# A change to a kernel

A Trainium2 kernel in raw Bass. Each change is traced through the code before it is run; then its result is given, and at the end why.

## The inputs

The reference program's inputs, by name, type and shape:

~~~text
x: float32 [1024, 512]
src: int32 [17408]
dst: int32 [17408]
L0_gnn_W_rel1: float32 [512, 512]
L0_gnn_b_rel1: float32 [512]
L0_gnn_W_root1: float32 [512, 512]
L0_gnn_W_lin1: float32 [512, 512]
L0_gnn_b_lin1: float32 [512]
L0_gnn_W_rel2: float32 [512, 512]
L0_gnn_b_rel2: float32 [512]
L0_gnn_W_root2: float32 [512, 512]
L0_gnn_W_lin2: float32 [512, 512]
L0_gnn_b_lin2: float32 [512]
L0_mix_ln1_s: float32 [2, 512]
L0_mix_ln1_b: float32 [2, 512]
L0_mix_Wq: float32 [2, 512, 512]
L0_mix_bq: float32 [2, 512]
L0_mix_Wk: float32 [2, 512, 512]
L0_mix_bk: float32 [2, 512]
L0_mix_Wv: float32 [2, 512, 512]
L0_mix_bv: float32 [2, 512]
L0_mix_Wo: float32 [2, 512, 512]
L0_mix_bo: float32 [2, 512]
L0_mix_proj: float32 [2, 256, 64]
L0_mix_ln2_s: float32 [2, 512]
L0_mix_ln2_b: float32 [2, 512]
L0_mix_W1: float32 [2, 512, 2048]
L0_mix_b1: float32 [2, 2048]
L0_mix_W2: float32 [2, 2048, 512]
L0_mix_b2: float32 [2, 512]
L0_ffn_router_w: float32 [512, 8]
L0_ffn_w1: float32 [8, 512, 32]
L0_ffn_b1: float32 [8, 32]
L0_ffn_w2: float32 [8, 32, 512]
L0_ffn_b2: float32 [8, 512]
L0_ffn_gamma: float32 [8, 512]
L0_ffn_beta: float32 [8, 512]
~~~

## The kernel

This version passes the check below. Parts that the changes do not touch are left out, as marked.

~~~python
import concourse.bass as bass
from concourse import mybir
from contextlib import ExitStack
N, D, P = 1024, 512, 128
NT, KT = N // P, D // P
H = 2
NH, DH, M = 8, 64, 256
MT = M // P
E_TOT = 2 * 8192 + 1024
EC = E_TOT // P
GC = 4
EG = EC // GC
EXP, EF = 8, 32
SET = 32
FC = 4
LAYERS = 2
EPS_LN, EPS_MOE, EPS_K = 1e-5, 1e-6, 1e-4
DN = float(DH) ** -0.25
SLOTS, PIECES = 4, 2
MIX_SLOTS = 4 + 2 * FC
GNN_SLOTS = 4
HELPED = 2
N_SLOTS = LAYERS * MIX_SLOTS + LAYERS * GNN_SLOTS
BANKS = 4
f32, f32r = mybir.dt.float32, mybir.dt.float32r
bf16, f16, i32, u32 = mybir.dt.bfloat16, mybir.dt.float16, mybir.dt.int32, mybir.dt.uint32
RMAX = bass.bass_isa.ReduceOp.max
ALU, ACT, AX = mybir.AluOpType, mybir.ActivationFunctionType, mybir.AxisListType
def numbered(names):
    return {name: i for i, name in enumerate(names)}
STEPS = NH // 2 * (NT // 2)
def by_halves(product):
    return [(*product, m, h) for h in range(H) for m in range(KT)]
def normed_product(turned, product):
    blocks = by_halves(product)
    turns = [[(turned, h, k) for k in range(KT)] for h in range(H)]
    return turns[0] + blocks[:KT - 1] + turns[1] + blocks[KT - 1:]
F0_ORDER = normed_product("n2", ("f", 0))
N1_ORDER = [("n1", h, k) for h in range(H) for k in range(KT)]
QK_ORDER = by_halves(("k",)) + by_halves(("q",))
MIX_A = numbered(
# ... lines 42 to 47 left out
def attention_order():
    for g in range(STEPS + 2):
        pair, s = divmod(g, NT // 2)
        if s == 0 and g < STEPS:
            yield "ctx", pair
            if pair + 1 < NH // 2:
                yield "ddk", pair + 1
        if g < STEPS:
            yield "ddq", g
        if 1 <= g <= STEPS:
            yield "tr", g - 1
        if g >= 2:
            yield "at", g - 2
def ddk_jobs(pair):
    return [("ddk", pair, s, j) for s in range(NT // 2) for j in range(2)]
def ring_v_attention():
    for what, g in attention_order():
        if what == "ddk":
            yield from ddk_jobs(g)
        elif what != "ddq":
            yield from ((what, g, j) for j in range(2))
FFN_ORDER = [("f", 0), ("f", 1), ("g", 0), ("f", 2), ("g", 1), ("f", 3), ("g", 2), ("g", 3)]
MIX_V = numbered(
    [("v", t) for t in range(NT)]
    + [("norm", 0), ("turned", 0), ("norm", 1)]
    + ddk_jobs(0)
    + [("turned", 1), ("norm", 2), ("turned", 2), ("norm", 3), ("turned", 3)]
    + list(ring_v_attention())
    + [("wo", t) for t in range(NT)]
    + [("g", c, t) for c in range(FC) for t in range(NT)]
)
NA, NV = len(MIX_A), len(MIX_V)
assert NA % BANKS == 0 and NV % BANKS == 0
MIX_SPLIT = numbered([n for n in MIX_A if n[0] in ("n1", "o", "n2", "f")])
NS = len(MIX_SPLIT)
MIX_W = numbered(["q", "v", "k", "o"] + FFN_ORDER)
def expert_order():
    for step in range(NT + NT // 2):
        if step < NT:
            yield from (("z", q, step) for q in range(2))
        if step >= NT // 2:
            yield from (("gamma", q, step - NT // 2) for q in range(2))
            yield "beta", step - NT // 2
EXPERT_V = numbered(
    ["logits"]
# ... lines 93 to 96 left out
def build(nc, x, ends_c, wstream, cols, rows, projt, gcols, b1col, small, w2, ident_c, headmask_c,
          repl_c, iota_c, group_c, iota8_c, high_c, lin_row_c, xt_d, out):
    ctx = ExitStack()
    with ctx:
        sem = lambda name: ctx.enter_context(nc.semaphore(name))
        sb = lambda name, shape, dt=f32: ctx.enter_context(nc.sbuf_tensor(name, shape, dt))
        ident = sb("ident", [P, P])
        iota8 = sb("iota8", [P, 2 * EXP])
        high_rows = sb("high_rows", [3 * SET, 2])
        headmask = sb("headmask", [P, KT, NH])
        headmask_r = sb("headmask_r", [P, KT, NH], f32r)
        proj_r = sb("proj_hi", [P, M], f32r), sb("proj_lo", [P, M], f32r)
        col_sb = sb("col_sb", [P, 40])
        gcol_sb = sb("gcol_sb", [P, LAYERS * 8])
        b1_sb = sb("b1_sb", [P, 2])
        ndiag = sb("ndiag", [P, 2, NT, NH])
        stats = sb("stats", [P, NT, 6])
        mv = sb("mv", [P, 2 * NT, 2])
        vare = sb("vare", [P, 2 * NT])
        rstd = sb("rstd", [P, 2 * NT])
        nhalf = sb("nhalf", [P, 2 * NT])
        kmax = sb("kmax", [P, NH // 2, 2, NT // 2])
        kmax1 = sb("kmax1", [P, NH // 2, 2])
        kall = sb("kall", [P, NH // 2, 2])
        nkall = sb("nkall", [P, NH // 2, 2])
        kbias = sb("kbias", [P, NH // 2, 2, NT])
        qmax = sb("qmax", [P, 2, 2, 2])
        qbias = sb("qbias", [P, 4, 2, 2])
# ... lines 125 to 135 left out
        KB = 1024
        offs, top = {}, (nc.sbuf_base + 31) // 32 * 32
        for name, size in [("slots", 64 * KB), ("stage", 8 * KB), ("xm", 16 * KB), ("ht", 32 * KB), ("q", 16 * KB),
                           ("k", 16 * KB), ("v", 16 * KB + 256), ("nat", 16 * KB), ("work", 8 * KB), ("rows", 6 * KB + 32),
                           ("ctx", 2 * KB + 32)]:
            offs[name] = top
            top += size
        assert top <= nc.sbuf_usable_end
        arena = sb("arena", [P, (top - offs["slots"]) // 4])
        at = lambda name, shape, dt, region, skip=0: nc.alloc_sbuf_tensor_at(name, shape, dt, offset=offs[region] + skip)
        Whi = at("w_hi", [P, SLOTS, KT, 512], f32r, "slots")
        Wlo = at("w_lo", [P, SLOTS, KT, 512], f32r, "slots", 32 * KB)
        stage = at("stage", [P, 2, 1024], f32, "stage")
        Xm = at("xm", [P, NT, D], f32, "xm")
        hT = at("ht_hi", [P, KT, N], f32r, "ht"), at("ht_lo", [P, KT, N], f32r, "ht", 16 * KB)
        kS = [at(f"k_stacked{j}", [P, NH // 2, N], f32r, region) for j, region in enumerate("qk")]
        qS = [at(f"q_stacked{j}", [P, NH // 2, N], f32r, "slots", 8 * KB + 32 * KB * j) for j in range(2)]
        V = at("v_sb", [P, NT, NH // 2, 2 * (DH + 1)], f32, "v")
        nat = at("nat", [P, NT, D], f32, "nat")
        nat1 = at("nat1", [P, NT, D], f32, "k")
        sq = at("sq", [P, 2, 512], f32, "work")
        sq_lo = at("sq_lo", [P, 2, 512], f32r, "work")
        sq_hi = at("sq_hi", [P, 2, 512], f32r, "work", 4 * KB)
        norm_rows = at("norm_rows", [NH, 512], f32, "ctx")
        expk = at("expk", [P, 2, NT, M], f32, "nat")
        work = at("work", [P, 4, 512], f32, "work")
        rows_sb = at("rows_sb", [P, 3, D], f32, "rows")
        vsum = at("vsum", [P, NH // 2, 2 * (DH + 1)], f32, "rows", 4 * KB)
        proj_sb = at("proj_sb", [P, M], f32, "ctx")
        ctx_sb = at("ctx_sb", [P, 2, 2, MT, DH + 1], f32, "ctx")
        fT = [(at("f0_hi", [P, KT, N], f32r, "q"), at("f0_lo", [P, KT, N], f32r, "k")),
              (at("f1_hi", [P, KT, N], f32r, "v"), at("f1_lo", [P, KT, N], f32r, "v", 16 * KB))]
        xt = at("xt_hi", [P, KT, N], f32r, "slots", 16 * KB), at("xt_lo", [P, KT, N], f32r, "slots", 48 * KB)
        x_again = at("x_again", [P, NT, D], f32, "q")
        adj = at("adj", [P, NT, N], f32, "q")
        Pr = at("p_hi", [P, NT, D], f32r, "v"), at("p_lo", [P, NT, D], f32r, "v", 16 * KB)
# ... lines 172 to 176 left out
        hot_src = at("hot_src", [P, GC, N], bf16, "work")
        iota = at("iota", [P, N], f16, "rows")
        hot_dst = at("hot_dst", [P, GC, P], bf16, "rows", 2 * KB)
        zeros = at("zeros", [P, P], bf16, "rows", 3 * KB)
        adj_nat = [at("adj_nat0", [P, 512], f32, "ctx"), at("adj_nat1", [P, 512], f32, "rows", 3 * KB + 256)]
        lin_row = at("lin_row", [P, D], f32, "rows")
        lin_sum = at("lin_sum", [P, 2, D], f32, "rows", 2 * KB)
        Xf = at("xf", [P, NT, D], f32, "k")
        h1 = at("h1", [P, 2, N], f32, "q")
# ... lines 186 to 206 left out
        gshift = at("gshift", [P, 2 * NT], f32, "work", 3392)
        router_r = at("router_r", [P, KT, 2 * EXP], f32r, "ctx")
        ut = [at("ut0", [P, 2, D], f32, "work", 4 * KB), at("ut1", [P, 2, D], f32, "q", 8 * KB)]
        weighted = [at(f"weighted{n}", [P, 2, D], f32, "v", 20 * KB + 256 + 4 * KB * n) for n in range(2)]
        psA = ctx.enter_context(nc.psum_tensor("ps_a", [P, BANKS, 512], f32))
        psV = ctx.enter_context(nc.psum_tensor("ps_v", [P, BANKS, 512], f32))
        a_full, a_empty = sem("a_full"), sem("a_empty")
        v_full, v_empty = sem("v_full"), sem("v_empty")
        consts_in, x_in, par_in, ends_in, iota_in = (sem(s) for s in
            ("consts_in", "x_in", "par_in", "ends_in", "iota_in"))
        xt_stored, xt_in, xt_high = sem("xt_stored"), sem("xt_in"), sem("xt_high")
        w_in = [sem("w_in0"), sem("w_in1")]
        w_split = sem("w_split")
        staged, split = sem("staged"), sem("split")
        sq_high, sq_split, sq_summed, mask_ready = sem("sq_high"), sem("sq_split"), sem("sq_summed"), sem("mask_ready")
        sq_ready, hi_ready, proj_split = sem("sq_ready"), sem("hi_ready"), sem("proj_split")
        normed = sem("normed")
# ... lines 224 to 247 left out
        XT = H * KT
        A_BASE, V_BASE, S_BASE = XT + LAYERS * NA, LAYERS * NV, LAYERS * NS
        GA = A_BASE
        MA_T = [GA + LAYERS * 16 - 8 + 6 * h for h in range(H)]
        MA_R = [MA_T[1] + KT + h for h in range(H)]
        MA_H = [MA_T[0] + KT, MA_R[1] + 1]
        GV = V_BASE
        GV_X = GV + LAYERS * NT
        MV = GV_X + NT
        SP_G = S_BASE
        SP_M = SP_G + LAYERS * 16 - 8
        NORM_X, NORM_MIX = 0, 2 * NT
        NORM_M = LAYERS * NORM_MIX + NT // 2
        LN_FIRST, LN_MIX, LN_M, LN_Y = 2, 4, 4 + 4 * LAYERS, 6 + 4 * LAYERS
        W_GNN = LAYERS * MIX_SLOTS
        def free(i):
            return i + 1
        def done(i):
            return i + (1 + BANKS)
        def hold(engine):
            engine.sem_inc(held, 1)
        def nodes(t):
            return slice(t * P, (t + 1) * P)
        def half(h):
            return slice(h * 512, (h + 1) * 512)
        def group_bounds(engine, b):
            load = lambda n, least, most: engine.value_load(bound_i[0:1, n, bass.ds(b, 1)], min_val=least, max_val=most)
            return load(0, 0, EG - 1), load(1, 1, EG), load(4, 0, (NT + 1) * EG)
        def expert_done(engine, *name):
            engine.wait_ge(v_empty, done(MV + EXPERT_V[name if len(name) > 1 else name[0]]))
        block = ctx.enter_context(nc.Block())
        @block.sync
        def _(sp):
            sp.dma_start(ends_i[:], ends_c).then_inc(ends_in, 16)
            sp.dma_start(group_no[:], group_c.partition_broadcast(P)).then_inc(ends_in, 16)
            sp.dma_start(ident[:], ident_c).then_inc(consts_in, 16)
            sp.dma_start(headmask[:], headmask_c).then_inc(consts_in, 16)
            sp.dma_start(gcol_sb[:], gcols).then_inc(consts_in, 16)
            sp.dma_start(b1_sb[:], b1col).then_inc(consts_in, 16)
            sp.dma_start(iota8[:], iota8_c).then_inc(consts_in, 16)
            sp.dma_start(high_rows[:], high_c).then_inc(consts_in, 16)
            for j in range(PIECES):
                sp.dma_start(stage[:, j, :], wstream[0, j]).then_inc(w_in[j], 16)
            def load(s):
                for j in range(PIECES):
                    sp.wait_ge(w_split, s * PIECES + (j - 1))
                    sp.dma_start(stage[:, j, :], wstream[s, j]).then_inc(w_in[j], 16)
# ... lines 295 to 306 left out
        def _(pe):
            def mm3(ps, left, right, first, last):
                nc.tensor.matmul(ps, left[0], right[0], start=first, stop=False)
                nc.tensor.matmul(ps, left[0], right[1], start=False, stop=False)
                return nc.tensor.matmul(ps, left[1], right[0], start=False, stop=last)
            def part(tensors, k, columns):
                return tensors[0][:, k, columns], tensors[1][:, k, columns]
            def weight(slot, k, columns=slice(0, 512)):
                return Whi[:, slot, k, columns], Wlo[:, slot, k, columns]
            def bank_a(i, base=0):
                pe.wait_ge(a_empty, base + free(i))
                return psA[:, i % BANKS, :]
            def bank_v(i, base=0):
                pe.wait_ge(v_empty, base + free(i))
                return psV[:, i % BANKS, :]
            def turn(ps, sources, full):
                for n, source in enumerate(sources):
                    last = nc.tensor.transpose(ps[:, nodes(n)], source, ident[:])
                last.then_inc(full, 1)
            def into_t(w, right, m, h, ps):
                for k in range(KT):
                    last = mm3(ps, w(k, nodes(m)), part(right, k, half(h)), k == 0, k == KT - 1)
                return last
            def into_nat(w, left, t, ps):
                for k in range(KT):
                    last = mm3(ps, part(left, k, nodes(t)), w(k), k == 0, k == KT - 1)
                return last
            def slot_of(n):
                return lambda k, columns=slice(0, 512): weight(n, k, columns)
            pe.wait_ge(consts_in, 96)
            pe.wait_ge(mask_ready, 1)
            for n in range(XT):
                h, k = divmod(n, KT)
# ... lines 340 to 342 left out
            def mix_layer(L):
                a0, v0, s0 = L * NA + XT, L * NV, L * NS
                def bank(ring, name):
                    return bank_a(MIX_A[name], a0) if ring == "a" else bank_v(MIX_V[name], v0)
                def written_a(name):
                    pe.wait_ge(a_empty, a0 + done(MIX_A[name]))
                def written_v(name):
                    pe.wait_ge(v_empty, v0 + done(MIX_V[name]))
                def weight_slot(name):
                    pe.wait_ge(w_split, L * (MIX_SLOTS * PIECES) + (MIX_W[name] + 1) * PIECES)
                    return slot_of(MIX_W[name] % SLOTS)
                def need_split(name):
                    pe.wait_ge(split, s0 + done(MIX_SPLIT[name]))
                def turn_normed(name):
                    which, h, k = name
                    source = nat1 if which == "n1" else nat
                    pe.wait_ge(normed, L * NORM_MIX + (NT * (which == "n2") + 4 * (h + 1)))
                    turn(bank("a", name), [source[:, 4 * h + n, nodes(k)] for n in range(4)], a_full)
                def sum_squares(n):
                    _, m, h = QK_ORDER[n]
                    quarter = n // KT
                    if m == 0:
                        bank("v", ("norm", quarter))
                    ps = psV[0:NH, MIX_V[("norm", quarter)] % BANKS, :]
                    pe.wait_ge(sq_split, L * len(QK_ORDER) + (n + 1))
                    for i, squares in enumerate((sq_hi, sq_lo)):
                        last = nc.tensor.matmul(ps, headmask_r[:, m, :], squares[:, n % 2, :], start=m == 0 and i == 0,
                                                stop=m == KT - 1 and i == 1)
                    last.then_inc(*((v_full, 1) if m == KT - 1 else (sq_summed, 1)))
                def turn_norms(quarter):
                    ps = bank("v", ("turned", quarter))
                    written_v(("norm", quarter))
                    for n in range(4):
                        last = nc.tensor.transpose(ps[:, n * NH:(n + 1) * NH], norm_rows[:, nodes(n)], ident[0:NH, 0:NH])
                    last.then_inc(v_full, 1)
                def scores(source, pair, s, banks, full):
                    for n in range(2):
                        for j in range(2):
                            for i in range(2):
                                last = nc.tensor.matmul(banks[j][:, M * n:M * (n + 1)],
                                                        source[j][:, pair, nodes(2 * s + n)], proj_r[i][:],
                                                        start=i == 0, stop=i == 1)
                            if n == 1:
                                last.then_inc(full, 1)
                def ddk(pair):
                    for s in range(NT // 2):
                        scores(kS, pair, s, [bank("v", ("ddk", pair, s, j)) for j in range(2)], v_full)
# ... lines 390 to 398 left out
                for i, name in enumerate(QK_ORDER):
                    which, m, h = name
                    slot = weight_slot(which)
                    into_t(slot, hT, m, h, bank("a", name)).then_inc(a_full, 1)
                    if i:
                        sum_squares(i - 1)
                    if i in (5, 13):
                        turn_norms(i // 4 - 1)
                    if i == 8:
                        pe.wait_ge(proj_split, L * 2 + 2)
                        ddk(0)
                        turn_norms(1)
                sum_squares(len(QK_ORDER) - 1)
                turn_norms(3)
                for what, g in attention_order():
                    pair, s = divmod(g, NT // 2)
                    if what == "ddk":
                        ddk(g)
                    elif what == "ddq":
                        scores(qS, pair, s, [bank("a", ("ddq", g, j)) for j in range(2)], a_full)
                    else:
                        if what == "ctx":
                            written_a(("q", g, H - 1))
                        for j in range(2):
                            ps = bank("v", (what, g, j))
                            if what == "ctx":
                                pe.wait_ge(expk_done, L * NH * NT + (2 * g + j + 1) * NT)
                                if g == 0 and j == 0:
                                    pe.wait_ge(vsum_added, L * (NT - 1) + NT)
# ... lines 428 to 435 left out
                                last.then_inc(v_full, 1)
                            elif what == "tr":
                                written_a(("ddq", g, j))
                                turn(ps, [work[:, j, M * n + m * P:M * n + (m + 1) * P]
                                          for m in range(MT) for n in range(2)], v_full)
                            else:
                                written_v(("tr", g, j))
                                for n in range(2):
                                    for m in range(MT):
                                        last = nc.tensor.matmul(ps[:, n * (DH + 1):(n + 1) * (DH + 1)],
                                                                work[:, 2 + j, nodes(2 * m + n)],
                                                                ctx_sb[:, pair % 2, j, m, :],
                                                                start=m == 0, stop=m == MT - 1)
                                last.then_inc(v_full, 1)
                written_v(("at", STEPS - 1, 1))
                for h in range(H):
                    for k in range(KT):
                        turn(bank("a", ("o", h, k)), [V[:, 4 * h + n, k, 1:1 + P] for n in range(4)], a_full)
                slot = weight_slot("o")
                for t in range(NT):
                    need_split(("o", t // 4, KT - 1))
                    into_nat(slot, hT, t, bank("v", ("wo", t))).then_inc(v_full, 1)
                    if t == NT - 3:
                        for name in F0_ORDER[:KT]:
                            turn_normed(name)
                for kind, c in FFN_ORDER:
                    slot = weight_slot((kind, c))
# ... lines 463 to 541 left out
            def turn_experts_input(h):
                pe.wait_ge(normed, NORM_M + 4 * (h + 1))
                for k in range(KT):
                    turn(bank_a(MA_T[h] + k), [Xf[:, 4 * h + n, nodes(k)] for n in range(4)], a_full)
# ... lines 546 to 554 left out
            def expert_bank(*name):
                return bank_v(MV + EXPERT_V[name if len(name) > 1 else name[0]])
            def hidden(h):
                pe.wait_ge(split, done(SP_M + KT * h + 3))
                for m in range(2):
                    ps = bank_a(MA_H[h] + m)
                    for k in range(KT):
                        last = mm3(ps, part(w1, k, nodes(m)), part(hT, k, half(h)), k == 0, k == KT - 1)
                    last.then_inc(a_full, 1)
            def route(h):
                ps = bank_a(MA_R[h])[0:2 * EXP, :]
                pe.wait_ge(split, done(SP_M + KT * h + 3))
                for i in range(2):
                    for k in range(KT):
                        last = nc.tensor.matmul(ps, router_r[:, k, :], hT[i][:, k, half(h)], start=i == 0 and k == 0,
                                                stop=i == 1 and k == KT - 1)
                last.then_inc(a_full, 1)
# ... lines 572 to 592 left out
            def rows_of(q, count=2 * EXP):
                return slice(SET * q, SET * q + count)
# ... lines 595 to 619 left out
        def _(act):
# ... lines 621 to 623 left out
            def evacuate(i, n, base_a, base_s, func, own_wait=False, **how):
                act.wait_ge(a_full, base_a + (i + 1))
                act.wait_ge(split, base_s + free(n))
                if own_wait:
                    hold(act)
                nc.scalar.activation(work[:, n % 4, :], psA[:, i % BANKS, :], func, **how).then_inc(a_empty, 1)
            def load_parameters(L):
                act.dma_start(col_sb[:], cols[L]).then_inc(par_in, 16)
                act.dma_start(proj_sb[:], projt[L]).then_inc(par_in, 16)
                act.dma_start(rows_sb[:], rows[L].partition_broadcast(P)).then_inc(rows_in, 16)
            load_parameters(0)
            for s in range(HELPED):
# ... lines 636 to 644 left out
            def mix_layer(L):
# ... lines 646 to 652 left out
                def out(name, func, **how):
                    evacuate(MIX_A[name], MIX_SPLIT[name], a0, s0, func, **how)
                def column(n):
                    return col_sb[:, n:n + 1]
# ... lines 657 to 659 left out
                act.wait_ge(split, s0 + done(MIX_SPLIT[N1_ORDER[-1]]))
                def exp_k(pair, first, last):
                    act.wait_ge(kbias_ready, L * (NH // 2) + (pair + 1))
                    for n in range(first, last):
                        j, t = divmod(n, NT)
                        nc.scalar.activation(expk[:, j, t, :], expk[:, j, t, :], ACT.Exp, scale=DN,
                                             bias=kbias[:, pair, j, t:t + 1]).then_inc(expk_done, 1)
                for n, name in enumerate(QK_ORDER):
# ... lines 668 to 671 left out
                    if n >= 2:
                        if (n - 1) % KT:
                            act.wait_ge(sq_summed, L * 12 + (n - 1 - (n - 1) // KT))
                        else:
                            act.wait_ge(v_full, v0 + (MIX_V[("norm", (n - 2) // KT)] + 1))
                    nc.scalar.activation(sq[:, n % 2, :], psA[:, i % BANKS, :], ACT.Square,
                                         bias=bias).then_inc(sq_ready, 1)
                    for j in range(2):
                        head = slice(DH * j, DH * (j + 1))
                        last = nc.scalar.activation(dest[j][head, m, half(h)], psA[head, i % BANKS, :],
                                                    ACT.Identity, bias=bias[head, :])
                    last.then_inc(hi_ready, 1)
                    if n >= 12:
                        exp_k(0, 4 * (n - 12), 4 * (n - 11))
                for g in range(STEPS):
                    pair, s = divmod(g, NT // 2)
                    for j in range(2):
                        i = MIX_A[("ddq", g, j)]
                        act.wait_ge(qbias_ready, L * 2 * STEPS + (2 * g + j + 1))
                        if g:
                            act.wait_ge(v_full, v0 + (MIX_V[("tr", g - 1, j)] + 1))
                        for n in range(2):
                            last = nc.scalar.activation(work[:, j, M * n:M * (n + 1)],
                                                        psA[:, i % BANKS, M * n:M * (n + 1)], ACT.Exp, scale=DN,
                                                        bias=qbias[:, g % 4, j, n:n + 1])
                        last.then_inc(a_empty, 1)
                        if s and pair + 1 < NH // 2:
                            part_ = 2 * (s - 1) + j
                            exp_k(pair + 1, (2 * NT * part_ + 5) // 6, (2 * NT * (part_ + 1) + 5) // 6)
                for h in range(H):
                    for k in range(KT):
# ... lines 703 to 712 left out
            def gbias(L, n):
                return gcol_sb[:, bass.ds(L * 8 + n, 1)]
# ... lines 715 to 725 left out
            with act.Fori(0, NT) as b:
                act.wait_ge(adj_full, b + 1)
                hold(act)
                for s in range(2):
                    last = nc.scalar.activation(adj_nat[s][:], psA[:, s, :], ACT.Copy,
# ... lines 731 to 733 left out
                for s in range(2):
                    act.wait_ge(adj_turned, b * 2 + (s + 1))
                    hold(act)
                    nc.scalar.activation(adj[:, 4 * s:4 * s + 4, bass.ts(b, P)],
                                         psA[:, 2 + s, :].rearrange("p (a b) -> p a b", b=P), ACT.Copy).then_inc(adj_done, 1)
# ... lines 739 to 748 left out
            def hidden(h):
                for m in range(2):
                    i = MA_H[h] + m
                    act.wait_ge(a_full, i + 1)
                    nc.scalar.activation(h1[:, m, half(h)], psA[:, i % BANKS, :], ACT.Relu,
                                         bias=b1_sb[:, m:m + 1]).then_inc(a_empty, 1)
# ... lines 755 to 774 left out
        def _(pool):
# ... lines 776 to 779 left out
            def low_weight(s, slot):
                for j in range(PIECES):
                    whole = slice(2 * j, 2 * j + 2)
                    hi, lo = (w[:, slot, whole, :].rearrange("p a b -> p (a b)") for w in (Whi, Wlo))
                    pool.wait_ge(w_high, s * PIECES + (j + 1))
                    nc.gpsimd.tensor_tensor(lo, stage[:, j, :], hi.bitcast(f32), ALU.subtract).then_inc(w_split, 1)
            def split_weight(s, slot, pieces=range(PIECES)):
                for j in pieces:
                    whole = slice(2 * j, 2 * j + 2)
                    hi, lo = (w[:, slot, whole, :].rearrange("p a b -> p (a b)") for w in (Whi, Wlo))
                    pool.wait_ge(w_in[j], s * 16 + 16)
                    hold(pool)
                    nc.gpsimd.tensor_copy(hi, stage[:, j, :]).then_inc(w_high, 1)
                    pool.wait_ge(w_high, s * PIECES + (j + 1))
                    nc.gpsimd.tensor_tensor(lo, stage[:, j, :], hi.bitcast(f32), ALU.subtract).then_inc(w_split, 1)
            def inverse_deviation(base, n, columns, eps=EPS_LN):
                pool.wait_ge(var_ready, base + (n + 1))
                hold(pool)
                nc.gpsimd.tensor_scalar(vare[:, columns], mv[:, columns, 1], eps, None, ALU.add).then_inc(eps_added, 1)
                pool.wait_ge(eps_added, base + (n + 1))
                nc.gpsimd.tensor_tensor(rstd[:, columns], vare[:, columns], nhalf[:, columns], ALU.pow).then_inc(rstd_ready, 1)
            def both_halves(base, n, eps=EPS_LN):
                for h in range(H):
                    inverse_deviation(base, n + h, slice(4 * h, 4 * h + 4), eps)
# ... lines 804 to 813 left out
            def then(instruction):
                bound_steps[0] += 1
                instruction.then_inc(bound_step, 1)
                pool.wait_ge(bound_step, bound_steps[0])
# ... lines 818 to 831 left out
            def mix_layer(L):
                a0, v0 = L * NA + XT, L * NV
                w_base = L * MIX_SLOTS
                def load(n, last_user):
                    ring, name = last_user
                    if ring == "a":
                        pool.wait_ge(a_full, a0 + (MIX_A[name] + 1))
                    else:
                        pool.wait_ge(v_full, v0 + (MIX_V[name] + 1))
                    split_weight(w_base + n, n % SLOTS)
                def add_row(r, ready):
                    pool.wait_ge(rows_in, L * 16 + 16)
                    pool.wait_ge(normed, L * NORM_MIX + ready)
                    for t in range(NT):
                        nc.gpsimd.tensor_tensor(Xm[:, t, :], Xm[:, t, :], rows_sb[:, r, :], ALU.add).then_inc(bias_added, 1)
# ... lines 847 to 854 left out
                for pair in range(NH // 2):
                    pool.wait_ge(kmax_ready, L * (NH // 2) + (pair + 1))
                    hold(pool)
                    nc.gpsimd.partition_all_reduce(kall[:, pair, :], kmax1[:, pair, :], P, RMAX).then_inc(kall_ready, 1)
# ... lines 859 to 887 left out
            pool.wait_ge(moe_in, 48)
            pool.wait_ge(consts_in, 96)
            nc.gpsimd.tensor_copy(repl_r[:], repl[:]).then_inc(small_step, 1)
            nc.gpsimd.tensor_copy(small_hi[:], small_sb[:]).then_inc(small_step, 1)
# ... lines 892 to 899 left out
            def add_experts(t):
                expert_done(pool, "gamma", 1, t)
                both = weighted[t % 2]
                nc.gpsimd.tensor_tensor(both[:, 0, :], both[:, 0, :], both[:, 1, :], ALU.add).then_inc(p_chain, 1)
                pool.wait_ge(p_chain, t + 2)
                expert_done(pool, "beta", t)
                nc.gpsimd.tensor_tensor(Xm[:, t, :], Xm[:, t, :], both[:, 0, :], ALU.add).then_inc(summed, 1)
# ... lines 907 to 913 left out
        def _(dve):
            dve.sem_inc(v_empty, BANKS)
            dve.sem_inc(split, BANKS)
            def statistics(source, columns, last_of=4):
                for t in columns:
                    last = nc.vector.bn_stats(stats[:, t % NT, :], source(t))
                    if (t + 1) % last_of == 0:
                        last.then_inc(stats_done, 1)
            def aggregate(columns, count):
                dve.wait_ge(stats_done, count)
                hold(dve)
                for t in columns:
                    last = nc.vector.bn_aggr(mv[:, t, :], stats[:, t % NT, :])
                last.then_inc(var_ready, 1)
            def half_tiles(h):
                return range(4 * h, 4 * h + 4)
            def deviations(source, base=0, n=0):
                for h in range(H):
                    statistics(source, half_tiles(h))
                    aggregate(half_tiles(h), base + (n + h + 1))
            def normalise_half(source, dest, sem_, h, base=0, n=0):
                dve.wait_ge(rstd_ready, base + (n + h + 1))
                for t in half_tiles(h):
                    nc.vector.tensor_scalar(dest[:, t, :], source(t), mv[:, t, 0:1], rstd[:, t:t + 1],
                                            ALU.subtract, ALU.mult).then_inc(sem_, 1)
            def normalise(source, dest, sem_, base=0, n=0):
                deviations(source, base, n)
                for h in range(H):
                    normalise_half(source, dest, sem_, h, base, n)
            def split_block(n, base, hi, lo, after=None):
                dve.wait_ge(a_empty, after)
                nc.vector.tensor_copy(hi, work[:, n % 4, :]).then_inc(high, 1)
                dve.wait_ge(high, base + (n + 1))
                nc.vector.tensor_tensor(lo, work[:, n % 4, :], hi.bitcast(f32), ALU.subtract).then_inc(split, 1)
            steps = [0]
            def then(instruction):
                steps[0] += 1
                instruction.then_inc(v_chain, 1)
                dve.wait_ge(v_chain, steps[0])
            dve.wait_ge(ends_in, 32)
            nc.vector.tensor_copy(ends_f[:], ends_i[:])
            then(nc.vector.tensor_scalar(block_i[:], ends_i[:, 1, :], 7, None, ALU.arith_shift_right))
            then(nc.vector.tensor_copy(block_f[:], block_i[:]))
            for r in range(2):
                for b in range(NT):
                    last = nc.vector.scalar_tensor_tensor(out=spans[:, r, b, :], in0=block_f[:], scalar=float(b),
                                                          in1=group_no[:, r, :], op0=ALU.is_equal, op1=ALU.mult)
            then(last)
            nc.vector.tensor_reduce(span_p[:], spans[:], axis=AX.X, op=ALU.max).then_inc(span_ready, 1)
            dve.wait_ge(x_in, 16 * NT)
            residual = lambda t: Xm[:, t, :]
            normalise(lambda t: nat[:, t, :], Xm, x_normed)
            dve.wait_ge(x_normed, NT)
            deviations(residual, 0, LN_FIRST)
            def split_input(h):
                for k in range(KT):
                    n = h * KT + k
                    dve.wait_ge(xt_high, n + 1)
                    nc.vector.tensor_tensor(xt[1][:, k, half(h)], psA[:, n % BANKS, :],
                                            xt[0][:, k, half(h)].bitcast(f32), ALU.subtract).then_inc(a_empty, 1)
            dve.wait_ge(consts_in, 96)
            nc.vector.tensor_copy(headmask_r[:], headmask[:]).then_inc(mask_ready, 1)
            split_input(0)
            normalise_half(residual, nat1, normed, 0, 0, LN_FIRST)
            split_input(1)
            def mix_layer(L):
                a0, v0, s0 = L * NA + XT, L * NV, L * NS
                def job(*name):
                    i = MIX_V[name]
                    dve.wait_ge(v_full, v0 + (i + 1))
                    return psV[:, i % BANKS, :]
                def split_t(name, tensors, k, h):
                    split_block(MIX_SPLIT[name], s0, tensors[0][:, k, half(h)], tensors[1][:, k, half(h)],
                                after=a0 + done(MIX_A[name]))
# ... lines 988 to 1004 left out
                def split_squares(n):
                    dve.wait_ge(sq_ready, L * len(QK_ORDER) + (n + 1))
                    nc.vector.tensor_copy(sq_hi[:, n % 2, :], sq[:, n % 2, :]).then_inc(sq_high, 1)
                    dve.wait_ge(sq_high, L * len(QK_ORDER) + (n + 1))
                    nc.vector.tensor_tensor(sq_lo[:, n % 2, :], sq[:, n % 2, :], sq_hi[:, n % 2, :].bitcast(f32),
                                            ALU.subtract).then_inc(sq_split, 1)
                def take_norms(quarter):
                    ps = job("norm", quarter)
                    nc.vector.tensor_scalar(norm_rows[:], ps[0:NH, :], -0.5 * DN * DN, None, ALU.mult).then_inc(v_empty, 1)
                def take_turned(quarter):
                    is_q, h = divmod(quarter, H)
                    ps = job("turned", quarter)
                    nc.vector.tensor_copy(ndiag[:, 1 - is_q, 4 * h:4 * h + 4, :],
                                          ps[:, 0:4 * NH].rearrange("p (t j) -> p t j", j=NH)).then_inc(v_empty, 1)
                def low_parts(n):
                    which, m, h = QK_ORDER[n]
                    i, dest = MIX_A[QK_ORDER[n]], qS if which == "q" else kS
                    column = 8 + 4 * (which == "k") + m
                    dve.wait_ge(hi_ready, L * len(QK_ORDER) + (n + 1))
                    for j in range(2):
                        head, other = (slice(DH * x, DH * (x + 1)) for x in (j, 1 - j))
                        last = nc.vector.scalar_tensor_tensor(out=dest[j][other, m, half(h)], in0=psA[head, i % BANKS, :],
                                                              scalar=col_sb[head, column:column + 1],
                                                              in1=dest[j][head, m, half(h)].bitcast(f32),
                                                              op0=ALU.add, op1=ALU.subtract)
                    last.then_inc(a_empty, 1)
                def ddk(pair):
                    for s in range(NT // 2):
                        for j in range(2):
                            ps = job("ddk", pair, s, j)
                            nc.vector.tensor_scalar(expk[:, j, 2 * s:2 * s + 2, :],
                                                    ps.rearrange("p (t m) -> p t m", m=M), 1.0, -3.0e38, ALU.mult, ALU.max,
                                                    accum_out=kmax[:, pair, j, s:s + 1]).then_inc(v_empty, 1)
                    dve.wait_ge(v_empty, v0 + done(MIX_V[("ddk", pair, NT // 2 - 1, 1)]))
                    nc.vector.tensor_reduce(kmax1[:, pair, :], kmax[:, pair, :, :], axis=AX.X,
                                            op=ALU.max).then_inc(kmax_ready, 1)
                def k_bias(pair):
                    dve.wait_ge(kall_ready, L * (NH // 2) + (pair + 1))
                    nc.vector.tensor_scalar(nkall[:, pair, :], kall[:, pair, :], -DN, None, ALU.mult).then_inc(nkall_done, 1)
                    dve.wait_ge(nkall_done, L * (NH // 2) + (pair + 1))
                    for j in range(2):
                        last = nc.vector.tensor_scalar(kbias[:, pair, j, :], ndiag[:, 1, :, 2 * pair + j],
                                                       nkall[:, pair, j:j + 1], None, ALU.add)
                    last.then_inc(kbias_ready, 1)
                for n in range(len(QK_ORDER)):
                    split_squares(n)
                    low_parts(n)
                    if n in (4, 8, 12):
                        take_norms(n // 4 - 1)
                    if n in (5, 13):
                        take_turned(n // 4 - 1)
                    if n == 8:
                        ddk(0)
                        take_turned(1)
                    if n == 9:
                        k_bias(0)
                take_norms(3)
                take_turned(3)
                for what, g in attention_order():
                    pair, s = divmod(g, NT // 2)
                    if what == "ddk":
                        ddk(g)
                        continue
                    for j in range(2):
                        if what == "ctx":
                            ps = job("ctx", g, j)
                            nc.vector.tensor_copy(ctx_sb[:, g % 2, j, :, :],
                                                  ps[:, 0:MT * (DH + 1)].rearrange("p (m d) -> p m d", m=MT)).then_inc(v_empty, 1)
                        elif what == "ddq":
                            i = MIX_A[("ddq", g, j)]
                            dve.wait_ge(a_full, a0 + (i + 1))
# ... lines 1076 to 1078 left out
                            nc.vector.scalar_tensor_tensor(out=qbias[:, g % 4, j, :], in0=qmax[:, g % 2, j, :], scalar=-DN,
                                                           in1=ndiag[:, 0, 2 * s:2 * s + 2, 2 * pair + j], op0=ALU.mult,
                                                           op1=ALU.add).then_inc(qbias_ready, 1)
                        elif what == "tr":
                            ps = job("tr", g, j)
                            if g:
                                dve.wait_ge(v_full, v0 + (MIX_V[("at", g - 1, j)] + 1))
                            nc.vector.tensor_scalar(work[:, 2 + j, :], ps, EPS_K, None, ALU.add).then_inc(v_empty, 1)
                        else:
                            ps = job("at", g, j)[:, 0:2 * (DH + 1)].rearrange("p (t d) -> p t d", t=2)
                            nc.vector.reciprocal(rden[:, g % 2, j, :], ps[:, :, DH * j]).then_inc(rden_done, 1)
                            dve.wait_ge(rden_done, L * 2 * STEPS + (2 * g + j + 1))
                            nc.vector.tensor_tensor(V[:, 2 * s:2 * s + 2, pair, 1 + DH * j:1 + DH * (j + 1)], ps[:, :, 1 - j:1 - j + DH],
                                                    rden[:, g % 2, j, :].unsqueeze(2).to_broadcast([P, 2, DH]),
                                                    ALU.mult).then_inc(v_empty, 1)
                    if what == "ddq" and s == 0 and pair + 1 < NH // 2:
                        k_bias(pair + 1)
                for h in range(H):
                    for k in range(KT):
                        split_t(("o", h, k), hT, k, h)
                def onto_residual(name, t):
                    ps = job(*name)
                    nc.vector.tensor_tensor(Xm[:, t, :], ps, Xm[:, t, :], ALU.add).then_inc(v_empty, 1)
                def final_residual(name, t, n):
                    onto_residual(name, t)
                    dve.wait_ge(v_empty, v0 + done(MIX_V[name]))
                    statistics(residual, [t])
                    if t % 4 == 3:
                        aggregate(half_tiles(t // 4), L * 4 + (n + t // 4 + 1))
# ... lines 1108 to 1142 left out
            def take_p(t, i, base, p_base):
                dve.wait_ge(v_full, base + (i + 1))
                hold(dve)
                nc.vector.tensor_copy(Pr[0][:, t, :], psV[:, i % BANKS, :]).then_inc(p_high, 1)
                dve.wait_ge(p_high, p_base)
                nc.vector.tensor_tensor(Pr[1][:, t, :], psV[:, i % BANKS, :], Pr[0][:, t, :].bitcast(f32),
                                        ALU.subtract).then_inc(v_empty, 1)
            def one_hots(b):
                first, end, base = group_bounds(dve, b)
                with dve.Fori(first, end) as c:
                    for u in range(2):
                        dve.wait_ge(hot_used, (c + base) * 2 + (u + 1))
                        for chunk in (2 * u, 2 * u + 1):
                            edge = c * GC + chunk
                            nc.vector.tensor_scalar(hot_dst[:, chunk, :], iota[:, bass.ts(b, P)],
                                                    ends_f[:, 1, bass.ds(edge, 1)], None, ALU.is_equal)
                            last = nc.vector.tensor_scalar(hot_src[:, chunk, :], iota[:],
                                                           ends_f[:, 0, bass.ds(edge, 1)], None, ALU.is_equal)
                        last.then_inc(hot_ready, 1)
# ... lines 1162 to 1172 left out
                def split_stage(stage_):
                    for h in range(H):
                        dve.wait_ge(a_full, L * 16 + (GA + 8 * stage_ + KT * (h + 1)))
                        for m in range(KT):
                            n = 8 * stage_ + KT * h + m
                            split_block(SP_G + n, L * 16, hT[0][:, m, half(h)], hT[1][:, m, half(h)],
                                        after=L * 16 + done(GA + n))
# ... lines 1180 to 1184 left out
            def split_experts_input(h):
                for k in range(KT):
                    n = h * KT + k
                    split_block(SP_M + n, 0, hT[0][:, k, half(h)], hT[1][:, k, half(h)], after=done(MA_T[h] + k))
# ... lines 1189 to 1212 left out
            def expert_job(*name):
                i = MV + EXPERT_V[name if len(name) > 1 else name[0]]
                dve.wait_ge(v_full, i + 1)
                return psV[:, i % BANKS, :]
# ... lines 1217 to 1285 left out
def kernel(**inputs):
# ... lines 1287 to 1293 left out
    def slot(w):
        return w.reshape(PIECES, 2, P, 512).transpose(0, 2, 1, 3).reshape(PIECES, P, 1024)
    def columns(v):
        return v.reshape(-1, P).T
# ... lines 1298 to 1314 left out
    data = {
# ... lines 1316 to 1326 left out
        "high_c": np.tile(np.repeat([[1, 0], [0, 1], [1, 0], [1, 0]], EXP, axis=0), (3, 1)).astype(np.float32),
# ... lines 1328 to 1333 left out
        "iota8_c": np.tile(np.arange(EXP, dtype=np.float32), (P, 2)),
# ... lines 1335 to 1337 left out
    aps = {n: nc.dram_tensor(n, v.shape, mybir.dt.from_np(v.dtype), kind="ExternalInput").ap() for n, v in data.items()}
    out = nc.dram_tensor("out", (N, D), f32, kind="ExternalOutput").ap()
    xt_d = nc.dram_tensor("xt_d", (2, P, KT, N), f32, kind="Internal").ap()
# ... lines 1341 to 1344 left out
~~~

## The check

Each version is built for the chip and then run in the instruction-level simulator with its race detector on. The run must end, and the outputs must be finite and agree with the reference within bounds. A version can fail by a data race, a semaphore race, a deadlock, NaN or inf, wrong values, a read of memory that it has not written, or a refusal by the build. The simulator fills memory that was never written with NaN and refuses most reads of bytes that still belong to an earlier tile.

## Change 1, to the kernel above

~~~diff
--- before.py
+++ after.py
@@ -66,12 +66,14 @@
             yield from ddk_jobs(g)
         elif what != "ddq":
             yield from ((what, g, j) for j in range(2))
+            if (what, g) == ("ctx", 0):
+                yield "turned", 3
 FFN_ORDER = [("f", 0), ("f", 1), ("g", 0), ("f", 2), ("g", 1), ("f", 3), ("g", 2), ("g", 3)]
 MIX_V = numbered(
     [("v", t) for t in range(NT)]
     + [("norm", 0), ("turned", 0), ("norm", 1)]
     + ddk_jobs(0)
-    + [("turned", 1), ("norm", 2), ("turned", 2), ("norm", 3), ("turned", 3)]
+    + [("turned", 1), ("norm", 2), ("turned", 2), ("norm", 3)]
     + list(ring_v_attention())
     + [("wo", t) for t in range(NT)]
     + [("g", c, t) for c in range(FC) for t in range(NT)]
@@ -371,7 +373,9 @@
                     last.then_inc(*((v_full, 1) if m == KT - 1 else (sq_summed, 1)))
                 def turn_norms(quarter):
                     ps = bank("v", ("turned", quarter))
+                    hold(pe)
                     written_v(("norm", quarter))
+                    hold(pe)
                     for n in range(4):
                         last = nc.tensor.transpose(ps[:, n * NH:(n + 1) * NH], norm_rows[:, nodes(n)], ident[0:NH, 0:NH])
                     last.then_inc(v_full, 1)
@@ -409,7 +413,6 @@
                         ddk(0)
                         turn_norms(1)
                 sum_squares(len(QK_ORDER) - 1)
-                turn_norms(3)
                 for what, g in attention_order():
                     pair, s = divmod(g, NT // 2)
                     if what == "ddk":
@@ -447,6 +450,8 @@
                                                                 ctx_sb[:, pair % 2, j, m, :],
                                                                 start=m == 0, stop=m == MT - 1)
                                 last.then_inc(v_full, 1)
+                        if (what, g) == ("ctx", 0):
+                            turn_norms(3)
                 written_v(("at", STEPS - 1, 1))
                 for h in range(H):
                     for k in range(KT):
@@ -681,8 +686,8 @@
                         last = nc.scalar.activation(dest[j][head, m, half(h)], psA[head, i % BANKS, :],
                                                     ACT.Identity, bias=bias[head, :])
                     last.then_inc(hi_ready, 1)
-                    if n >= 12:
-                        exp_k(0, 4 * (n - 12), 4 * (n - 11))
+                    if n >= 10:
+                        exp_k(0, (2 * NT * (n - 10) + 5) // 6, (2 * NT * (n - 9) + 5) // 6)
                 for g in range(STEPS):
                     pair, s = divmod(g, NT // 2)
                     for j in range(2):
@@ -950,6 +955,8 @@
                 steps[0] += 1
                 instruction.then_inc(v_chain, 1)
                 dve.wait_ge(v_chain, steps[0])
+            dve.wait_ge(consts_in, 96)
+            nc.vector.tensor_copy(headmask_r[:], headmask[:]).then_inc(mask_ready, 1)
             dve.wait_ge(ends_in, 32)
             nc.vector.tensor_copy(ends_f[:], ends_i[:])
             then(nc.vector.tensor_scalar(block_i[:], ends_i[:, 1, :], 7, None, ALU.arith_shift_right))
@@ -971,8 +978,6 @@
                     dve.wait_ge(xt_high, n + 1)
                     nc.vector.tensor_tensor(xt[1][:, k, half(h)], psA[:, n % BANKS, :],
                                             xt[0][:, k, half(h)].bitcast(f32), ALU.subtract).then_inc(a_empty, 1)
-            dve.wait_ge(consts_in, 96)
-            nc.vector.tensor_copy(headmask_r[:], headmask[:]).then_inc(mask_ready, 1)
             split_input(0)
             normalise_half(residual, nat1, normed, 0, 0, LN_FIRST)
             split_input(1)
@@ -1059,7 +1064,6 @@
                     if n == 9:
                         k_bias(0)
                 take_norms(3)
-                take_turned(3)
                 for what, g in attention_order():
                     pair, s = divmod(g, NT // 2)
                     if what == "ddk":
@@ -1091,6 +1095,8 @@
                             nc.vector.tensor_tensor(V[:, 2 * s:2 * s + 2, pair, 1 + DH * j:1 + DH * (j + 1)], ps[:, :, 1 - j:1 - j + DH],
                                                     rden[:, g % 2, j, :].unsqueeze(2).to_broadcast([P, 2, DH]),
                                                     ALU.mult).then_inc(v_empty, 1)
+                    if (what, g) == ("ctx", 0):
+                        take_turned(3)
                     if what == "ddq" and s == 0 and pair + 1 < NH // 2:
                         k_bias(pair + 1)
                 for h in range(H):
~~~

### Trace

1. Hunks, in the diff's order.
   - Ring order: `("turned", 3)` leaves its place after `("norm", 3)` in `MIX_V` and comes after the two `("ctx", 0, j)` entries. This touches `psV` bank numbers and `v_full`/`v_empty` indices.
   - `turn_norms`: two `hold(pe)` calls, which increment `held`.
   - PE: `turn_norms(3)` moves from before the attention loop to after `ctx` 0. It reads `norm_rows`.
   - ACT: `exp_k(0, ...)` is spread over n = 10..15 instead of 12..15. It touches `expk`, `kbias_ready`, `expk_done`.
   - DVE: the `headmask_r` copy and its wait on `consts_in` move to the start of the stream.
   - DVE: `take_turned(3)` moves from before the attention loop to after `ctx` 0. It reads `psV` and writes `ndiag`.

2. Ring numbering. The entries are v 0..7, norm0 8, turned0 9, norm1 10, ddk(0) 11..18, turned1 19, norm2 20, turned2 21, norm3 22. After the change ctx(0,0) is 23, ctx(0,1) 24 and turned3 25, then ddk(1) starts at 26. Before, turned3 was 23. `attention_order` at g = 0 yields `ctx 0` first, then `ddk 1`, so the generator puts turned3 exactly between them. PE issues ctx 0, then `turn_norms(3)`, then ddk(1). DVE consumes in the same order. The total is unchanged, so `NV % BANKS == 0` still holds. Banks are 23%4 = 3, 24%4 = 0, 25%4 = 1. Does bank 1 come free in time? `free(25)` is 26, and with the initial 4 increments that means 22 evacuations, so index 21 has been taken; it was the last user of bank 1. The numbering is consistent.

3. The two `hold(pe)` calls. They are `engine.sem_inc(held, 1)`. No printed line waits on `held`, and other engines already increment it. An increment alone blocks nothing and orders nothing between engines, so these add no protection to the transposes either.

4. ACT's `exp_k` ranges. With NT = 8, the bounds (16k+5)//6 for k = 0..6 are 0, 3, 6, 8, 11, 14, 16. All sixteen blocks are covered once, so `expk_done` gains 16 as before. Can the earlier wait deadlock? At n = 10 ACT has already issued `hi_ready` for n = 10 and then needs `kbias_ready` 1. DVE gives that at its own n = 9, after `low_parts(9)`, needing `sq_ready` and `hi_ready` only up to 10. DVE also needs `kall_ready` from Pool, after `kmax_ready` that DVE sent at n = 8. Part of Pool's `mix_layer` before that reduction is left out, so what Pool waits for there is not visible; the printed lines show no edge from ACT's later work. The exponentials read what `ddk(0)` wrote into `expk`, ordered through kmax and kbias. Nothing printed closes a cycle.

5. The `headmask_r` move. SP issues six constant DMAs of 16 on `consts_in`: ident, headmask, gcol, b1, iota8, high_rows, giving 96. None waits for DVE. DVE therefore passes the wait, writes `headmask_r` (its own `sb` tensor, not in the arena) and increments `mask_ready` once. PE's `wait_ge(mask_ready, 1)` precedes its reads. `ends_in` is waited for afterwards and its DMAs are issued before the constants. This move closes.

6. Consumers of `ndiag` after the move. `take_turned(3)` is quarter 3: `is_q` = 1, h = 1, so it writes `ndiag[:, 0, 4:8, :]`. The first reader is qbias with s = 2, at g = 2, reading `ndiag[:, 0, 4:6, ...]`. It is many DVE instructions later, and DVE passes `v_full` waits on later jobs between them. The earlier g = 0 and 1 use rows 0..3, from quarter 2. The destination is early enough.

7. Source of the moved transposes. `turn_norms(3)` reads `norm_rows[:, nodes(n)]`, and `norm_rows = at("norm_rows", [NH, 512], f32, "ctx")`. It occupies bytes 0..2047 of region "ctx" on partitions 0..7. Who else writes there? `ctx_sb = at("ctx_sb", [P, 2, 2, MT, DH + 1], f32, "ctx")`, which is 2·2·2·65·4 = 2080 bytes at the same offset, on all 128 partitions. For g = 0, `ctx_sb[:, 0, 0]` is bytes 0..519 and `ctx_sb[:, 0, 1]` is bytes 520..1039. So the two ctx copies cover columns 0..259 of `norm_rows`: nodes 0 and 1 fully, and part of nodes 2.

8. Is the DVE copy into `ctx_sb` ordered after PE's transposes? DVE runs `take_norms(3)`, filling `norm_rows`, then `job("ctx", 0, 0)`, which waits for `v_full >= v0 + 24`, and writes `ctx_sb[:, 0, 0]`. That count is reached when PE finishes the first ctx group. `job("ctx", 0, 1)` waits for 25. PE's transposes of quarter 3 carry the 26th increment. Neither DVE wait includes it. Formerly `take_turned(3)` stood before the ctx copies and waited for the transposes' `v_full`, and that wait was what kept `norm_rows` alive. It now stands after both copies.

9. Does PE's side order it instead? Its waits are `free(25)` = 26, meaning index 21 has been taken, and `written_v(("norm", 3))` = 22 + 5 = 27, meaning 23 evacuations, through norm3. The ctx(0,0) copy would be the 24th and is not waited for. So PE may read before, during or after DVE's two writes. The Trainium skill says the engines run in parallel and synchronise only through semaphores, and that unsynced access to one memory is a real hazard. No semaphore joins this pair in either direction.

10. What values follow? PE issues the ctx(0,1) matmuls before the transposes, and DVE is released for ctx(0,0) after the first group. DVE's first copy may well land first, so quarter 3's diagonals would be read from context sums, giving a wrong `ndiag` and qbias. The left-out lines inside PE's ctx branch only complete the ctx matmuls between `vsum_added` and the `v_full` increment; DVE's copy branch is printed in full. The same pair recurs in layer 2.

11. Weighing. The ring renumbering, exp split and mask move close on the printed lines. The moved quarter-3 transposes read `norm_rows` while DVE writes `ctx_sb` over the same bytes, with no wait between them on any schedule. The race detector should report it; corrupted values would come only after that, and depend on timing. The forecast is a data race.

Verdict before the run: it fails with a data race (chance of passing: 4 in 100).

### Result

The version failed with a data race.

~~~text
RaceCondition: Single-core race (core 0)
WRITE(ctx_sb_71) without proper synchronization with prior op WRITE(norm_rows_65) which is DVE instruction #187, but this WRITE is only synchronized with DVE instructions through #184.
Prior Instruction I-7451 : DVE TensorScalarPtr wait:S[v_full]>=R[DVE_tmp_7366] out=[dt.float32@norm_rows_65_set:[[512, 8], [1, 512]]] in=[dt.float32@ps_v_set+1024:[[2048, 8], [1, 512]], -0.06250000000000001] op0=AluOpType.mult reverse0=False op1=AluOpType.bypass reverse1=False apply_transpose=False is_tensor_scalar_addr=False is_scalar_tensor_tensor=False is_tensor_tensor_scan=False negate_second_output=False  update:S[v_empty]++1
Current Instruction I-7455 : DVE TensorCopy wait:S[v_full]>=R[DVE_tmp_7452] out=[dt.float32@ctx_sb_71_set:[[520, 128], [1, 130]]] in=[dt.float32@ps_v_set+1536:[[2048, 128], [1, 130]]]  update:S[v_empty]++1
~~~

## Trying a fix

Step 8 found it: `ctx_sb_71` (I-7455) overwrites `norm_rows_65`, written by DVE #187, while its synchronization reaches only #184. A DVE wait for `("turned", 3)` before the g = 0 copies restores the missing order through PE and keeps the new ring order.

~~~diff
--- before.py
+++ after.py
@@ -1072,4 +1072,6 @@
                     for j in range(2):
                         if what == "ctx":
+                            if g == 0:
+                                dve.wait_ge(v_full, v0 + (MIX_V[("turned", 3)] + 1))
                             ps = job("ctx", g, j)
                             nc.vector.tensor_copy(ctx_sb[:, g % 2, j, :, :],
~~~

The 26th `v_full` increment follows PE's reads of `norm_rows`, and PE has waited for `norm` 3, so both earlier accesses precede the copies. PE needs only 23 evacuations there, none of them a ctx copy, so no cycle forms. `ndiag` is ready before g = 2. The remaining risk is a fault in the earlier `exp_k` work or left-out Pool lines that the first race hid. Chance of passing: 88 in 100.

The patched version passed the check.

The run confirms that the new wait removes the race and that no other fault shows in the version as a whole, which was not run on a chip. It cures the fault: both g = 0 copies now follow PE's transposes. It gives up their overlap with those transposes; the later `take_turned(3)` and the new ring order stay. Bytes of its own for `norm_rows`, if SBUF has room for them, would be another place to mend; that was not run.

## Why change 1 failed

The rule is the race detector's: a DVE write needs synchronization with an earlier write to the same bytes, even one from DVE itself. In the passing kernel `take_turned(3)` stood before the ctx copies, and its `v_full` came after `written_v(("norm", 3))`.

On a chip, PE's later transposes could read ctx data, since no semaphore orders them; the Trainium skill's overview page calls unsynced access by independent engines a real hazard (not run).

The trace in hindsight. Steps 7 to 9 decided it, and they hold.

The trace stated the pair as PE's read against DVE's `ctx_sb` write; the message reports two DVE writes. Both come from the same overlap and the same moved wait, and the trace did not list the write pair.

Steps 4 and 10 rested partly on left-out lines: Pool's earlier waits, and the PE ctx branch. The failing run stopped at the race and so left the deadlock doubt of step 4 open for layer 2. The patched version keeps the new `exp_k` ranges and passed, so that doubt did not come true there.

To carry over. When a consumer moves later in a stream, list the buffers that alias its source and check whether its old wait ordered their next writer, including a writer on the same engine as the earlier write.
